# A change to a kernel

A Trainium2 kernel in raw Bass. Each change is traced through the code before it is run; then its result is given, and at the end why.

## The inputs

From the reference program:

~~~python
kernel_name = 'mk_vit_tower_postln_d1_tok_img768_r4_0dd60a'
~~~

The reference program's inputs, by name, type and shape:

~~~text
x: float32 [64, 224, 224, 3]
L0_tok_W: float32 [768, 192]
L0_tok_b: float32 [192]
L0_tok_class_token: float32 [192]
L0_tok_pos_emb: float32 [197, 192]
L0_attn_w_attn: float32 [192, 576]
L0_attn_b_attn: float32 [576]
L0_attn_w_proj: float32 [192, 192]
L0_attn_b_proj: float32 [192]
L0_ffn_Wg: float32 [192, 8]
L0_ffn_W1: float32 [8, 192, 1024]
L0_ffn_W2: float32 [8, 512, 192]
~~~

## The kernel

This version passes the check below. Parts that the changes do not touch are left out, as marked.

~~~python
from contextlib import ExitStack
import concourse.bass as bass
from concourse import mybir
F32 = mybir.dt.float32
F32R = mybir.dt.float32r
F16 = mybir.dt.float16
BF16 = mybir.dt.bfloat16
I32 = mybir.dt.int32
U32 = mybir.dt.uint32
ALU = mybir.AluOpType
ACT = mybir.ActivationFunctionType
AX = mybir.AxisListType
P = 128
B, T, C = 64, 197, 192
N = B * T
NH, HD = 12, 16
KT = 768 // P
C2 = C - P
CH = C // 2
NPAIR = B // 2
TI = T + 1
TP = 2 * TI
T1 = TI - P
STEPS = NH
NSTEP = NPAIR * STEPS
E, K2 = 8, 2
CX = E + C
# ... lines 28 to 42 left out
TILES = [(im, hf, im * TI + hf * P, T1 if hf else P) for im in range(2) for hf in range(2)]
REAL = [T - P if hf else P for _, hf, _, _ in TILES]
VW1 = CH + NH // 2
# ... lines 46 to 48 left out
PIECES = [
    (0, 3, "MX1", 1), (1, 1, "QK0", 0), (2, 1, "QK1", 1), (3, 4, "PR1", 0), (4, 1, "QK2", 1),
    (6, 2, "MX0", 0), (7, 2, "V0", 1), (8, 2, "V1", 0), (9, 3, "PR0", 1), (9, 4, "RT", 0),
    (10, 2, "V2", 1), (11, 2, "V3", 0),
# ... lines 53 to 58 left out
def uses(bank, stages, before=None):
    names = [n for _, _, n, _ in PIECES]
    upto = names.index(before) if before else len(names)
    return sum(1 for _, st, _, b in PIECES[:upto] if b == bank and st in stages)
def uses_before(i, bank):
    if isinstance(i, int):
        return sum(uses(bank, stages_of(n)) for n in range(i))
    return i * uses(bank, ALL) + (uses_before(FIRST, bank) - FIRST * uses(bank, ALL))
# ... lines 67 to 72 left out
        for par in range(2):
# ... lines 74 to 76 left out
def wait(eng, sem, value):
    if not (isinstance(value, int) and value <= 0):
        eng.wait_ge(sem, value)
class Words:
    def __init__(self, eng, words):
        self.eng, self.words, self.n = eng, words, 0
    def wait(self, *waits):
        for sem, value in waits:
            wait(self.eng, sem, value)
        self.n += 1
        w = self.words
        self.eng.tensor_tensor(w[:, self.n:self.n + 1], w[:, 0:1], w[:, 0:1], ALU.add)
def is_step(n):
    return not isinstance(n, int) or 0 <= n < NSTEP
class Banks:
    def __init__(self, i, stages, full, drained):
        self.i, self.stages, self.full, self.drained = i, stages, full, drained
        self.bank = {name: b for _, _, name, b in PIECES}
    def pieces(self, step):
        return [name for s, st, name, _ in PIECES if s == step and st in self.stages]
    def count(self, name):
        b = self.bank[name]
        return uses_before(self.i, b) + uses(b, self.stages, name)
    def wait_free(self, eng, name):
        wait(eng, self.drained[self.bank[name]], self.count(name))
    def wait_full(self, eng, name):
        wait(eng, self.full[self.bank[name]], self.count(name) + 1)
    def is_drained(self, name):
        return self.drained[self.bank[name]], self.count(name) + 1
    def wait_drained(self, eng, name):
        wait(eng, *self.is_drained(name))
class Chain:
    def __init__(self, eng, sem, base):
        self.eng, self.sem, self.base, self.n = eng, sem, base, 0
    def mark(self, ins):
        self.n += 1
        return ins.then_inc(self.sem, 1)
    def sync(self):
        wait(self.eng, *self.last())
# ... lines 116 to 120 left out
def attention_block(nc, d):
    with ExitStack() as ctx:
        def sb(name, shape, dt):
            return ctx.enter_context(nc.sbuf_tensor(name, shape, dt))
        def sem(name):
# ... lines 126 to 138 stand in the diff
        masks = sb("masks", [P, 4, P], BF16)
        identb, maskb, onesb, lowb = (masks[:, n, :] for n in range(4))
        iota8, kbase = sb("iota8", [P, E], F32), sb("kbase", [P, 4, K2], F32)
        valid, tid = sb("valid", [P, 4], F32), sb("tid", [P, 4], F32)
        half = sb("half", [P, 4], F32)
# ... lines 144 to 153 left out
        q = [sb(f"q{n}", [P, 2, 2, NH // 2, TI], F32R) for n in range(2)]
        k = [sb(f"k{n}", [P, 2, NH // 2, TI], F32R) for n in range(2)]
        vp = [sb(f"vp{n}", [P, KV], F32) for n in range(2)]
        wtok = vp[0][:, 0:KT * 2 * P].rearrange("p (a b) -> p a b", a=KT)
        raw = vp[1][:, 0:2 * WA]
        hres = [sb(f"hres{n}", [P, 4, CX], F32) for n in range(2)]
        rm = [sb(f"rm{n}", [P, 2, P], F32) for n in range(2)]
        nm = [sb(f"nm{n}", [P, TI], F32R) for n in range(2)]
# ... lines 162 to 168 stand in the diff
        pay = [sb(f"pay{n}", [P, 4, C + 4], F32) for n in range(2)]
        top = sb("top", [P, 4, E], F32)
        topi = sb("topi", [P, 4, E], U32)
        idf, rank, over, sl = (sb(n, [P, 4, K2], F32) for n in ("idf", "rank", "over", "sl"))
        slot = [sb(f"slot{n}", [P, 4, K2], I32) for n in range(2)]
# ... lines 174 to 177 left out
        shift = sb("shift", [P, 4], F32)
        dif, ex, den = (sb(n, [P, 4], F32) for n in ("dif", "ex", "den"))
        G = [ctx.enter_context(nc.psum_tensor(f"G{n}", [P, 512], F32)) for n in range(2)]
        Y = ctx.enter_context(nc.psum_tensor("Y", [P, 512], F32))
        EB = ctx.enter_context(nc.psum_tensor("EB", [P, 512], F32))
        S = [ctx.enter_context(nc.psum_tensor(f"S{n}", [P, 512], F32)) for n in range(2)]
        ST = [ctx.enter_context(nc.psum_tensor(f"ST{n}", [P, 512], F32)) for n in range(2)]
        s_w, s_const = sem("weights_loaded"), sem("constants_ready")
        s_whi, s_wsplit, s_set = sem("weights_hi"), sem("weights_split"), sem("buffers_set")
        s_blank, s_clear, s_yclear = sem("blank_ready"), sem("lists_cleared"), sem("results_cleared")
        s_bias, s_qset, s_vset = sem("bias_product"), sem("q_and_k_set"), sem("v_set")
        full = [sem("general0_full"), sem("general1_full")]
        drained = [sem("general0_drained"), sem("general1_drained")]
# ... lines 191 to 198 left out
        s_vc, s_pv = sem("v_copied"), sem("pv_done")
        s_yc, s_rd, s_ym = sem("y_copied"), sem("reciprocal_ready"), sem("y_ready")
        s_rb = [sem("reciprocal_spread0"), sem("reciprocal_spread1")]
        s_d3 = sem("vector_step3")
        s_var, s_rstd = sem("variance_ready"), sem("rstd_ready")
        s_dif, s_ex = sem("gate_difference"), sem("gate_exp")
        s_shift = sem("mean_shift")
        s_x1, s_slot = sem("x1_ready"), sem("slots_ready")
        s_st1 = [sem("x1_stored0"), sem("x1_stored1")]
        s_sc = [sem("rows_scattered0"), sem("rows_scattered1")]
        s_avg, s_wg, s_wpg = sem("gate_average"), sem("gate_centred"), sem("gate_folded")
        loads = [(wpt, "wpt"), (wg, "wg"), (bpc, "bpc"), (bqk, "bqk"), (bv, "bv"), (bp, "bp"), (postab, "pos"),
# ... lines 211 to 215 left out
        def body_at(i):
            return Banks(i, stages_of(i) if isinstance(i, int) else ALL, full, drained)
# ... lines 218 to 224 left out
            return par if back % 2 == 0 else 1 - par
        block = ctx.enter_context(nc.Block())
        @block.sync
        def _(sp):
# ... lines 229 to 235 stand in the diff
            sp.dma_start(x[:], d["xt"][1]).then_inc(s_x, 16)
            def store_qk(g, par, t):
                g.wait_drained(sp, f"QK{t}")
                for n, src in enumerate((qk_hi, qk_lo)):
                    dst = d["qk"][par, n, :, t * P:(t + 1) * P, :].rearrange("m p c -> p m c")
                    sp.dma_start(dst, src[t][:].bitcast(F32).rearrange("p (m c) -> p m c", m=2))\
                        .then_inc(s_qkw[par], 16)
            def spread_q(par, im):
                for b in range(2):
                    for c, hl in enumerate((0, 0, 1)):
                        row = 2 * HD * c + HD * b
                        src = d["qk"][par, hl, im, b * C // 2:(b + 1) * C // 2, :]
                        sp.dma_start(q[par][row:row + HD, im, b].bitcast(F32),
                                     src.rearrange("(p j) c -> p j c", p=HD)).then_inc(s_qkr[im][par], 16)
            def spread_k(par, im):
                for c, hl in enumerate((0, 1, 0)):
                    row = 2 * HD * c
                    src = d["qk"][par, hl, im, C:2 * C, :]
                    sp.dma_start(k[par][row:row + 2 * HD, im].bitcast(F32),
                                 src.rearrange("(p j) c -> p j c", p=2 * HD)).then_inc(s_qkr[im][par], 16)
            def body(i, turn, par, stages):
                g = body_at(i)
                for s in range(STEPS):
                    n = (i - 1) * STEPS + s
# ... lines 260 to 266 stand in the diff
                        sp.wait_ge(s_x1, p + 1)
                        for t, (im, hf, _, _) in enumerate(TILES):
                            sp.dma_start(d["x1"][bass.ds(p * (2 * T) + (im * T + hf * P), REAL[t]), :],
# ... lines 270 to 276 stand in the diff
                    if s == 9 and 1 in stages:
                        wait(sp, s_st, (i - 1) * STEPS)
                        spread_q(par, 1)
                    if s == 10 and 1 in stages:
                        spread_k(par, 1)
            run_bodies(sp, body)
            for par in range(2):
                sp.wait_ge(s_st1[par], NPAIR // 2 * 4 * 16)
        @block.gpsimd
        def _(pool):
# ... lines 287 to 300 left out
                x_rest(0, t)
            def body(i, turn, par, stages):
                for s in range(STEPS):
                    m = (i - 1) * STEPS + (s - LAG)
# ... lines 305 to 310 stand in the diff
                        pool.affine_select(out=p32[b][:, :, 0:P], in_=p32[b][:, :, 0:P],
                                           compare_op=ALU.is_ge, fill=0.0, base=0,
                                           pattern=[[0, 2], [1, P]], channel_multiplier=-1)\
                            .then_inc(s_mask, 1)
                        pool.affine_select(out=p32[b][0:T1, :, TI:TI + T1],
                                           in_=p32[b][0:T1, :, TI:TI + T1],
# ... lines 317 to 325 stand in the diff
                        pool.indirect_dma_start(
                            d["lists"][:, :],
                            bass.IndirectOffsetOnAxis(ap=slot[o][0:REAL[t], t, c:c + 1], axis=0),
                            pay[o][0:REAL[t], t, first:first + ROW], None,
                            bounds_check=NSLOT - 1, oob_is_err=False).then_inc(s_sc[o], 16)
                    if s < KT and "E" in stages:
                        x_rest(i + 1, s)
            run_bodies(pool, body)
            for par in range(2):
                pool.wait_ge(s_sc[par], NPAIR // 2 * 8 * 16)
        @block.scalar
        def _(act):
            act.wait_ge(s_blank, 2)
            act.wait_ge(s_w, 16 * (len(loads) + 3))
            act.activation(wtok_hi[:], wtok, ACT.Copy).then_inc(s_whi, 1)
            act.wait_ge(s_wg, 2)
            act.activation(wa_hi[:].rearrange("p a b -> p (a b)"), raw, ACT.Copy).then_inc(s_whi, 1)
            def x_round(p, t):
                act.activation(x_hi[:, t], x[:, t], ACT.Copy).then_inc(s_xhi, 1)
# ... lines 345 to 347 left out
            def clear(i, s):
                if isinstance(i, int) and i < 4 and s % 3 == 1:
# ... lines 350 to 352 left out
                    src = blank[:, n % K2].rearrange("p t c -> p (t c)")
                    act.dma_start(dst, repeat(src, SEG // P // TRIES)).then_inc(s_clear, 16)
                if isinstance(i, int) and i in (4, 5) and s % 3 == 1:
# ... lines 356 to 359 left out
            def body(i, turn, par, stages):
                g = body_at(i)
                for s in range(STEPS):
                    m = (i - 1) * STEPS + (s - LAG)
                    if s % 3 == 2 and is_step((i - 1) * STEPS + (s - 1) - LAG_PV):
                        im, j, back = value_step(s - 1)
                        grp = j // 3
                        u = (i - back) * 4 + (im * 2 + grp)
                        wait(act, s_ym, u - 1)
                        act.wait_ge(s_pv, (i - 1) * STEPS + (s - LAG_PV))
                        act.activation(ysb[0:VW1, grp, :], Y[0:VW1, 0:TI], ACT.Copy).then_inc(s_yc, 1)
                    if is_step(m):
                        b = s % 3
                        act.wait_ge(s_st, m + 1)
                        wait(act, s_pv, m - 2)
                        act.activation(p32[b][:, :, 0:TI], ST[0][:, 0:TP].rearrange("p (h c) -> p h c", h=2),
                                       ACT.Exp, scale=SCALE)
                        act.activation(p32[b][0:T1, :, TI:TI + T1],
                                       ST[1][0:T1, 0:2 * T1].rearrange("p (h c) -> p h c", h=2),
                                       ACT.Exp, scale=SCALE).then_inc(s_exp, 1)
                    if s % 3 == 0 and is_step((i - 1) * STEPS + (s - 2) - LAG_PV):
                        im, j, back = value_step(s - 2)
                        grp = j // 3
                        u = (i - back) * 4 + (im * 2 + grp)
                        act.wait_ge(s_rd, u + 1)
                        src = rd[CH:VW1, grp, :].unsqueeze(1).broadcast_to([NH // 2, HD, TI])
                        act.dma_start(rb[:, grp, :], src).then_inc(s_rb[grp], 16)
                    if s == 0 and 1 in stages:
                        if not isinstance(i, int) or i >= 2:
                            body_at(i - 1).wait_drained(act, "V3")
                        for t in range(2):
                            act.wait_ge(s_ed, i * 2 + (t + 1))
                            act.activation((h0_hi, h1)[t][par][:], ht[t][:], ACT.Copy).then_inc(s_hhi, 1)
                    for name in g.pieces(s):
                        src = G[g.bank[name]]
                        if name[:2] == "QK":
                            t = int(name[2:])
                            if t == 0:
                                wait(act, s_qkw[1 - par], (turn + par) * (QW * 16))
                            g.wait_full(act, name)
                            act.activation(qk_hi[t][:], src[:, 0:TP], ACT.Identity,
                                           bias=bqk[:, t:t + 1]).then_inc(s_qkhi, 1)
                        elif name[:2] == "MX":
                            im = int(name[2])
                            g.wait_full(act, name)
                            wait(act, s_nmd[im], (i - 2 if im else i - 1) * 16)
                            act.activation(nm[im][0:NH, :], src[0:NH, 0:TI], ACT.Copy)\
                                .then_inc(drained[g.bank[name]], 1)
# ... lines 408 to 411 left out
                        elif name[0] == "V":
                            t = int(name[1])
                            im, hf, _, rows = TILES[t]
                            g.wait_full(act, name)
                            if t < 2:
                                wait(act, s_pv, (i - 2) * STEPS + 6)
                            else:
                                wait(act, s_pv, (i - 2) * STEPS + 12)
                            dst = bass.AP(vp[im], hf * NH * VW1,
# ... lines 421 to 432 stand in the diff
                        if s == 7:
                            ins.then_inc(s_x1, 1)
                    if s < KT and "E" in stages:
                        if s == 0:
# ... lines 437 to 439 left out
                    if s == 8 and "E" in stages and (not isinstance(i, int) or i + 2 < NPAIR):
# ... lines 441 to 447 left out
        def _(pe):
            pe.wait_ge(s_w, 16 * (len(loads) + 3))
            pe.wait_ge(s_set, SETS)
            for f in range(2):
                mm = pe.matmul(G[0][:, 0:E], share[:], wg[:, f, :], start=(f == 0), stop=(f == 1))
            mm.then_inc(s_avg, 1)
            pe.wait_ge(s_wg, 2)
            for h in range(2):
                for f in range(2):
                    mm = pe.matmul(G[1][0:CH, h * E:(h + 1) * E], wpt[:, f, h * CH:(h + 1) * CH], wgc[:, f, :],
                                   start=(f == 0), stop=(f == 1))
# ... lines 459 to 465 stand in the diff
            pe.wait_ge(s_wsplit, 1)
            def five(out, lhs, rhs):
                for n in range(5):
                    mm = pe.matmul(out, lhs[n], rhs[n], start=(n == 0), stop=(n == 4))
                return mm
            def embed(p, ft, k0):
                if ft == 0:
                    pe.wait_ge(s_xlo, p * KT + (k0 + 2))
                if k0 == 0:
                    wait(pe, s_ed, p * 2 + ft)
                w = slice(ft * P, (ft + 1) * P)
# ... lines 477 to 485 left out
            def turned_scores(im, j, qt, kt):
                rows = slice(0, ROWS_QK + 1)
                pe.matmul(ST[0][:, 0:TP], kt[rows, im, j, 0:P], qt[rows, im, :, j, :],
                          start=True, stop=True)
                return pe.matmul(ST[1][0:T1, 0:2 * T1], kt[rows, im, j, P:TI], qt[rows, im, :, j, P:TI],
                                 start=True, stop=True)
            def scores(im, j, qt, kt):
                rows = slice(0, ROWS_QK)
                for b in range(2):
                    pe.matmul(S[1][0:T1, b * TI:(b + 1) * TI], qt[rows, im, b, j, P:TI],
# ... lines 496 to 499 left out
                own = S[1][0:T1, 0:TP].rearrange("p (h c) -> p h c", h=2)[:, :, P:TI]
                return pe.matmul(own, identb[0:T1, 0:T1], repeat(maskb[0:T1, 0:T1], 2), start=False, stop=True)
            def values(im, j, b):
                for hh in range(2):
# ... lines 504 to 506 left out
                    pe.matmul(Y[0:VW1, 0:TI], v0, p32[b][:, hh, 0:TI],
                              start=(h % 6 == 0), stop=False)
                    mm = pe.matmul(Y[0:VW1, P:TI], v1, p32[b][0:T1, hh, TI:TI + T1],
                                   start=False, stop=(h % 6 == 5))
                return mm
            def body(i, turn, par, stages):
                g = body_at(i)
                for s in range(STEPS):
                    n = (i - 1) * STEPS + s
                    if is_step(n - LAG):
                        im, j, back = score_step(s)
                        pr = parity(par, back)
                        if j == 0:
                            pe.wait_ge(s_nmd[im], (i - back + 1) * 16)
                        wait(pe, s_exp, n - LAG)
# ... lines 522 to 528 stand in the diff
                    if is_step(n - LAG_PV):
                        im, j, back = value_step(s)
                        m = n - LAG_PV
                        if j % 3 == 0:
                            wait(pe, s_yc, (i - back) * 4 + (im * 2 + j // 3))
                        if j == 0:
                            pe.wait_ge(s_vset, 2)
                            pe.wait_ge(s_vc, (i - back) * 4 + (2 * im + 2))
                        pe.wait_ge(s_mask, m * 2 + 2)
                        values(im, j, (s + 1) % 3).then_inc(s_pv, 1)
                    for name in g.pieces(s):
                        b = g.bank[name]
                        if name[:2] == "MX":
# ... lines 542 to 544 left out
                            pe.transpose(G[b][:, 0:P], rm[im][:, 0, :], ident[:])
                            pe.transpose(G[b][:, P:TI], rm[im][0:T1, 1, :], ident[0:T1, 0:T1])\
                                .then_inc(full[b], 1)
                        elif name[:2] == "QK":
# ... lines 549 to 552 left out
                            w = slice(t * P, (t + 1) * P)
                            five(G[b][:, 0:TP],
# ... lines 555 to 558 left out
                        elif name[0] == "V":
                            t, hp = int(name[1]), 1 - par
                            g.wait_free(pe, name)
                            _, _, col, rows = TILES[t]
                            c = slice(col, col + rows)
                            w, v = slice(2 * C, WA), slice(2 * C, 3 * C + E)
                            out, outv = G[b][0:rows, 0:C + CX], G[b][0:rows, 0:CX]
# ... lines 566 to 570 left out
                                .then_inc(full[b], 1)
                        elif name[:2] == "PR":
                            im = int(name[2])
                            pe.wait_ge(s_ym, (i - (3 if im else 2)) * 4 + (2 * im + 2))
                            g.wait_free(pe, name)
# ... lines 576 to 583 stand in the diff
                            pe.wait_ge(s_dif, i - 2)
                            g.wait_free(pe, name)
                            w = 4 * K2 * E
                            pe.matmul(G[b][:, 0:w], onesb, acc[:, 0:4].rearrange("p a b -> p (a b)"),
                                      start=True, stop=False)
                            pe.matmul(G[b][:, 0:w], lowb, ohb[:].rearrange("p a b -> p (a b)"),
                                      start=False, stop=True)
                            pe.matmul(G[b][:, w:w + K2 * E], onesb, acc[:, 4], start=True, stop=True)\
                                .then_inc(full[b], 1)
                    if "E" in stages and s in EMBED:
                        embed(i + 1, *EMBED[s])
            run_bodies(pe, body)
        @block.vector
        def _(dve):
            for n in range(2):
                dve.memset(q[n][:].bitcast(F32), 0.0).then_inc(s_qset, 1)
# ... lines 600 to 605 stand in the diff
            dve.tensor_copy(bps[:], bpc[:].unsqueeze(2).broadcast_to([CH, 2, P])).then_inc(s_const, 1)
            dve.wait_ge(s_avg, 1)
            gates = raw.rearrange("p (a b) -> p a b", a=2)[:, :, 3 * C:3 * C + E]
# ... lines 609 to 615 stand in the diff
            dve.tensor_tensor(wa_lo[:].rearrange("p a b -> p (a b)"), raw,
# ... lines 617 to 623 stand in the diff
            dve.wait_ge(s_vset, 2)
            for n in range(2):
                dve.memset(bass.AP(vp[n], CH, [[KV, P], [6 * VW1, 4], [VW1 + 1, 6]]), 1.0).then_inc(s_vset, 1)
# ... lines 627 to 633 stand in the diff
                dve.scalar_tensor_tensor(
                    out=ht[t][:].rearrange("p (a b) -> p a b", a=2),
                    in0=EB[:, 0:TP].rearrange("p (a b) -> p a b", a=2),
                    scalar=1.0 / 255.0, in1=repeat(addend[:, t], 2),
                    op0=ALU.mult, op1=ALU.add).then_inc(s_ed, 1)
            embedded(0, 0)
            embedded(0, 1)
            def body(i, turn, par, stages):
                g = body_at(i)
                p = i - 3
                ch = Chain(dve, s_d3, p * D3)
                pb = pay[1 - par]
                for s in range(STEPS):
                    n = (i - 1) * STEPS + s
                    if 2 in stages:
                        im, j = s // 6, s % 6
                        if j == 0:
                            if im:
                                wait(dve, s_nmd[1], (i - 2) * 16)
                            else:
                                wait(dve, s_nmd[0], (i - 1) * 16)
# ... lines 655 to 657 left out
                                          AX.X, ALU.max, negate=True)
                        dve.tensor_reduce(rm[im][0:T1, 1, j:j + 7:6],
                                          S[1][0:T1, 0:TP].rearrange("p (h c) -> p h c", h=2),
                                          AX.X, ALU.max, negate=True).then_inc(s_m, 1)
                    if s % 3 == 2 and is_step(n - LAG_PV - 4):
# ... lines 663 to 669 stand in the diff
                        grp = j // 3
                        u = (i - back) * 4 + (im * 2 + grp)
                        wait(dve, s_ym, u - 1)
                        dve.wait_ge(s_yc, u + 1)
                        dve.reciprocal(rd[CH:VW1, grp, :], ysb[CH:VW1, grp, :])\
                            .then_inc(s_rd, 1)
                    if s == 0 and 1 in stages:
# ... lines 677 to 682 left out
                    for name in g.pieces(s):
                        b = g.bank[name]
                        src = G[b]
                        if name[:2] == "QK":
                            t = int(name[2])
                            dve.wait_ge(s_qkhi, i * 3 + (t + 1))
                            dve.scalar_tensor_tensor(
# ... lines 690 to 704 stand in the diff
                                rows = TILES[t][3]
                                ins = dve.tensor_tensor(r[0:rows, t, :],
                                                        src[0:rows, hf * CX:(hf + 1) * CX],
                                                        hr[0:rows, t, :], ALU.add)
                            ins.then_inc(drained[b], 1)
                            if name == "PR1":
                                body_at(i - 1).wait_drained(dve, "PR0")
                                g.wait_drained(dve, "PR1")
                                for t in range(4):
                                    ins = dve.bn_stats(stats[:, t, :], r[:, t, E:])
                                ch.mark(ins)
                                words.wait(ch.last())
                                for t in range(4):
# ... lines 718 to 723 stand in the diff
                            g.wait_full(dve, name)
                            w = 4 * K2 * E
                            ch.mark(dve.tensor_tensor(
                                pos[:], src[:, 0:w].rearrange("p (a b) -> p a b", a=4),
                                repeat(carry[:], 4), ALU.add))
                            ch.sync()
                            dve.tensor_tensor(carry[:], src[:, w:w + K2 * E], carry[:], ALU.add)\
                                .then_inc(drained[b], 1)
                            ch.mark(dve.tensor_tensor(po[:], pos[:], ohb[:], ALU.mult))
                            ch.sync()
                            ch.mark(dve.tensor_reduce(
                                rank[:], po[:].rearrange("p a (b c) -> p a b c", b=K2), AX.X, ALU.add))
                            ch.mark(dve.scalar_tensor_tensor(
                                out=sl[:], in0=idf[:], scalar=float(K2 * SEG), in1=kbase[:],
                                op0=ALU.mult, op1=ALU.add))
                    if s == 6 and 4 in stages:
                        words.wait(ch.last())
                        for t in range(4):
                            ins = dve.max(top[:, t, :], r[:, t, 0:E])
                        ch.mark(ins)
                        words.wait(ch.last())
                        for t in range(4):
                            ins = dve.max_index(topi[:, t, :], top[:, t, :], r[:, t, 0:E])
                        ch.mark(ins)
                    if s == 7 and 4 in stages:
                        ch.sync()
                        ch.mark(dve.tensor_copy(idf[:], topi[:, :, 0:K2]))
                        ch.sync()
                        ch.mark(dve.tensor_tensor(
                            oh[:], iota8[:].unsqueeze(1).unsqueeze(1).broadcast_to([P, 4, K2, E]),
                            idf[:].unsqueeze(3).broadcast_to([P, 4, K2, E]), ALU.is_equal))
                        ch.sync()
                        ch.mark(dve.tensor_tensor(
                            ohb[:], oh[:].rearrange("p a b c -> p a (b c)"),
                            valid[:].unsqueeze(2).broadcast_to([P, 4, K2 * E]), ALU.mult))
                        ch.sync()
                        for t in range(4):
                            ch.mark(dve.tensor_tensor(acc[:, t + 1], acc[:, t], ohb[:, t], ALU.add))
# ... lines 762 to 770 stand in the diff
                        ch.mark(dve.tensor_tensor(sl[:], sl[:], rank[:], ALU.add))
                        ch.sync()
                        ch.mark(dve.tensor_tensor(slot[o][:], sl[:], over[:], ALU.add))
                        dve.wait_ge(s_ex, p + 1)
                        ch.mark(dve.tensor_scalar(den[:], ex[:], 1.0, None, ALU.add))
                        ch.sync()
                        ch.mark(dve.reciprocal(pb[:, :, C + 2], den[:]))
                        ch.mark(dve.tensor_copy(pb[:, :, C + 3], tid[:]))
                        ch.mark(dve.tensor_scalar(pb[:, :, 1], tid[:], float(N), None, ALU.add))
                        ch.sync()
                        ch.mark(dve.tensor_scalar(tid[:], tid[:], float(2 * T), None, ALU.add))
                        dve.tensor_tensor(pb[:, :, 0], ex[:], pb[:, :, C + 2], ALU.mult)\
                            .then_inc(s_slot, 1)
# ... lines 784 to 797 stand in the diff
def expert_block(nc, d):
    CPE = K2 * SEG // TILE3
    NC2 = 2 * CPE
    W1C = 2 * 2 * HID
    with ExitStack() as ctx:
        def sb(name, shape, dt):
            return ctx.enter_context(nc.sbuf_tensor(name, shape, dt))
        def sem(name):
            return ctx.enter_context(nc.semaphore(name))
# ... lines 807 to 812 left out
        rows = [sb(f"rows{n}", [P, 3, ROW], F32) for n in range(2)]
# ... lines 814 to 841 left out
        def weight_piece(j):
            if j < 8:
                w = W1C // 8
                return slice(j * w, (j + 1) * w), (j // 4, slice(j % 4 * w, (j % 4 + 1) * w))
            m = (j - 8) * (HM // 2)
            return slice(W1C + m * C, W1C + (m + HM // 2) * C), slice(m, m + HM // 2)
        def parts(j, e):
            cols, to = weight_piece(j)
            src = raw[e][:, cols]
            if j < 8:
                return src, w1_hi[e][:, to[0], to[1]], w1_lo[e][:, to[0], to[1]]
            return src.rearrange("p (m c) -> p m c", c=C), w2[e][:, to, 0, :], w2[e][:, to, 1, :]
        block = ctx.enter_context(nc.Block())
        @block.sync
        def _(sp):
            sp.dma_start(ident[:], d["ident"]).then_inc(s_id, 16)
            for e in range(2):
                sp.dma_start(raw[e][:], d["wexp"][e]).then_inc(s_raw[e], 16)
            chunk_rows = d["lists"].rearrange("(n p t) c -> n p t c", p=P, t=3)
            with loop(sp, 0, E // 2) as it:
                for cc in range(NC2):
                    if cc < 2:
                        sp.wait_ge(s_split, it * NC2 + cc if cc else it * NC2)
                    else:
                        sp.wait_ge(s_split, it * NC2 + (cc - 1))
                    sp.dma_start(rows[cc % 2][:], chunk_rows[it * NC2 + cc])\
                        .then_inc(s_rows[cc % 2], 16)
                    if cc % CPE == 2:
                        e = cc // CPE
                        sp.wait_ge(s_wlo, it * 20 + 10 * (e + 1))
                        sp.dma_start(raw[e][:], d["wexp"][it * 2 + (e + 2)]).then_inc(s_raw[e], 16)
        @block.gpsimd
        def _(pool):
# ... lines 875 to 878 left out
            for j in range(10):
                src, hi, _ = parts(j, 0)
                pool.tensor_copy(hi, src).then_inc(s_whi, 1)
            def scatter(it, cc, t):
                n = 3 * cc + t
                words.wait((s_yout, it * (3 * NC2) + (n + 1)))
# ... lines 885 to 889 left out
            def columns_twice(it, cc):
                q, (x0, _, _) = cc % 2, layout(cc)
                words.wait((s_rows[q], it * (NC2 // 2 * 16) + 16 * (cc // 2 + 1)),
# ... lines 893 to 896 left out
            with loop(pool, 0, E // 2) as it:
                columns_twice(it, 0)
                for cc in range(NC2):
# ... lines 900 to 904 left out
                    words.wait((s_ug, it * (4 * NC2) + 4 * cc))
                    src, hi, _ = parts(j, e)
                    pool.tensor_copy(hi, src).then_inc(s_whi, 1)
# ... lines 908 to 915 left out
        def _(pe):
# ... lines 917 to 926 left out
            def first(it, cc, m):
# ... lines 928 to 936 left out
                for bank, c in ((GT[m % 2], HID + m * P), (UP[m % 2], m * P)):
                    w = slice(c, c + P)
                    for k, (a, b) in enumerate(((w1_hi[e][:, 0, w], x0_hi[q]), (w1_hi[e][:, 0, w], x0_lo[q]),
                                                (w1_lo[e][:, 0, w], x0_hi[q]), (w1_hi[e][:, 1, w], x1[q]),
                                                (w1_lo[e][:, 1, w], x1[q]))):
                        mm = pe.matmul(bank[:, 0:TILE3], a, b[:], start=(k == 0), stop=(k == 4))
                mm.then_inc(s_ug, 1)
            def second(it, cc, t):
# ... lines 945 to 951 left out
                c = slice(t * P, (t + 1) * P)
# ... lines 953 to 976 left out
        def _(act):
            def rows_hi(it, cc):
                act.wait_ge(s_xt, it * NC2 + (cc + 1))
                act.activation(x0_hi[cc % 2][:], XT[0][:, 0:TILE3], ACT.Copy).then_inc(s_xhi, 1)
                act.activation(x1[cc % 2][:], XT[1][:, 0:TILE3], ACT.Copy).then_inc(s_xhi, 1)
            def y_lo(it, cc, t):
                n = 3 * cc + t
                act.wait_ge(s_y, it * (3 * NC2) + (n + 1))
                act.activation(ylo[n % 2][:], Y[n % 2][:, C:2 * C], ACT.Copy,
                               scale=wt[cc % 4][:, t:t + 1]).then_inc(s_ylo, 1)
            def hidden_hi(it, cc, m):
                act.wait_ge(s_a, it * (4 * NC2) + (4 * cc + m + 1))
                act.activation(a_hi[cc % 2][:, m], a32[m % 2][:], ACT.Copy).then_inc(s_ahi, 1)
# ... lines 990 to 1005 left out
        def _(dve):
            def split_piece(k, j, e):
                dve.wait_ge(s_whi, k)
                src, hi, lo = parts(j, e)
                dve.tensor_tensor(lo, src, hi.bitcast(F32), ALU.subtract).then_inc(s_wlo, 1)
# ... lines 1011 to 1027 left out
            def y_out(it, cc, t):
# ... lines 1029 to 1032 left out
                dve.scalar_tensor_tensor(out=yout[q][:], in0=Y[n % 2][:, 0:C], scalar=wt[cc % 4][:, t:t + 1],
                                         in1=ylo[n % 2][:], op0=ALU.mult, op1=ALU.add).then_inc(s_yout, 1)
# ... lines 1035 to 1038 left out
            with loop(dve, 0, E // 2) as it:
                rows_lo(it, 0)
                for cc in range(NC2):
                    for m in range(HM):
                        dve.wait_ge(s_alo, it * (4 * NC2) + max(4 * cc + m - 1, 0))
                        dve.wait_ge(s_gate, it * (4 * NC2) + (4 * cc + m + 1))
                        dve.tensor_tensor(a32[m % 2][:], UP[m % 2][:, 0:TILE3], gate[m % 2][:], ALU.mult)\
# ... lines 1046 to 1056 left out
def last_block(nc, d, out):
    TPP = 6
    NB = 4
# ... lines 1060 to 1064 left out
    with ExitStack() as ctx:
        def sb(name, shape, dt):
            return ctx.enter_context(nc.sbuf_tensor(name, shape, dt))
        def sem(name):
            return ctx.enter_context(nc.semaphore(name))
# ... lines 1070 to 1072 left out
        mv = [sb(f"t_mv{n}", [P, TPP, 2], F32) for n in range(NB)]
        var, rstd, shift = ([sb(f"t_{name}_{n}", [P, TPP], F32) for n in range(NB)]
                            for name in ("var", "rstd", "shift"))
# ... lines 1076 to 1079 left out
        s_stat, s_mv, s_var, s_rstd = sem("t_stats"), sem("t_mean"), sem("t_variance"), sem("t_rstd")
        s_shift, s_o = sem("t_shift"), sem("t_out_ready")
# ... lines 1082 to 1097 left out
        def _(sp):
            def body(c, turn, q, rows, t):
                wait(sp, s_o, c - (NB - 1))
                for dst, v, ap, f in ((a, x_v, d["x1"], 0), (y0, y0_v, d["y"], 0), (y1, y1_v, d["y"], N)):
                    src = v[c] if rows == P else rest(ap, f)
                    sp.dma_start(dst[q][0:rows, 0:t, :], src).then_inc(s_in[q], 16)
            chunks(sp, body)
        @block.gpsimd
        def _(pool):
# ... lines 1107 to 1109 left out
            def power(c, q, rows, t):
                pool.wait_ge(s_var, c + 1)
                wait(pool, s_o, c - (NB - 1))
                pool.tensor_tensor(rstd[q][0:rows, 0:t], var[q][0:rows, 0:t], half[0:rows, 0:t],
                                   ALU.pow).then_inc(s_rstd, 1)
            def body(c, turn, q, rows, t):
                pool.wait_ge(s_in[q], (turn + 1) * 48)
                pool.tensor_tensor(a[q][0:rows, 0:t], a[q][0:rows, 0:t], y0[q][0:rows, 0:t],
                                   ALU.add).then_inc(s_sum, 1)
                if not isinstance(c, int) or c:
# ... lines 1120 to 1123 left out
        def _(dve):
            words = Words(dve, word_v)
            dve.wait_ge(s_half, 2)
            def turned_mean(c, q, rows, t):
                dve.wait_ge(s_rstd, c + 1)
                dve.scalar_tensor_tensor(out=shift[q][0:rows, 0:t], in0=mv[q][0:rows, 0:t, 0], scalar=-1.0,
                                         in1=rstd[q][0:rows, 0:t], op0=ALU.mult, op1=ALU.mult)\
                    .then_inc(s_shift, 1)
            def body(c, turn, q, rows, t):
                dve.wait_ge(s_sum, c + 1)
                dve.tensor_tensor(a[q][0:rows, 0:t], a[q][0:rows, 0:t], y1[q][0:rows, 0:t],
                                  ALU.add).then_inc(s_all, 1)
# ... lines 1136 to 1139 left out
                if not isinstance(c, int) or c:
                    turned_mean(c - 1, (q - 1) % NB, P, TPP)
                words.wait((s_stat, c + 1), (s_o, c - (NB - 1)))
                for n in range(t):
                    ins = dve.bn_aggr(mv[q][0:rows, n, :], stats[q][0:rows, n, :])
                ins.then_inc(s_mv, 1)
                dve.wait_ge(s_mv, c + 1)
                dve.tensor_scalar(var[q][0:rows, 0:t], mv[q][0:rows, 0:t, 1], EPS, None, ALU.add)\
# ... lines 1148 to 1151 left out
        def _(act):
            def body(c, turn, q, rows, t):
                wait(act, s_st[q], turn * 16)
                act.wait_ge(s_shift, c + 1)
                for n in range(t):
                    ins = act.activation(o[q][0:rows, n, :], a[q][0:rows, n, :], ACT.Identity,
                                         bias=shift[q][0:rows, n:n + 1], scale=rstd[q][0:rows, n:n + 1])
# ... lines 1159 to 1165 left out
def build(nc, d, out):
    d = dict(d)
    d["qk"] = nc.dram_tensor("qk_features", [2, 2, 2, 2 * C, TI], F32).ap()
# ... lines 1169 to 1174 left out
def kernel(x, L0_tok_W, L0_tok_b, L0_tok_class_token, L0_tok_pos_emb, L0_attn_w_attn,
# ... lines 1176 to 1184 left out
    xt = np.zeros((NPAIR, P, KT, 2, TI), f32)
# ... lines 1186 to 1191 left out
    def halves(w):
        return w.reshape(2, CH, -1).transpose(1, 0, 2)
# ... lines 1194 to 1198 left out
    ins["wp"] = halves(np.asarray(L0_attn_w_proj))
    ins["wpt"] = halves(np.asarray(L0_attn_w_proj).T)
    ins["bqk"] = ba[:2 * C].reshape(3, P).T
    ins["bv"] = ba[2 * C:].reshape(2, CH).T
    bp = np.asarray(L0_attn_b_proj)
    ins["bpc"] = bp.reshape(2, CH).T
    ins["bp"] = np.broadcast_to(np.concatenate([np.zeros(E, f32), bp]), (P, CX))
    def image_columns(t):
        full = np.zeros((C, TI), f32)
# ... lines 1208 to 1226 left out
    ins["tid"] = np.stack([im * T + hf * P + n for im, hf, _, _ in TILES], axis=1).astype(f32)
# ... lines 1228 to 1237 left out
~~~

## The check

Each version is built for the chip and then run in the instruction-level simulator with its race detector on. The run must end, and the outputs must be finite and agree with the reference within bounds. A version can fail by a data race, a semaphore race, a deadlock, NaN or inf, wrong values, a read of memory that it has not written, or a refusal by the build. The simulator fills memory that was never written with NaN and refuses most reads of bytes that still belong to an earlier tile.

## Change 1, to the kernel above

~~~diff
--- before.py
+++ after.py
@@ -126,13 +126,13 @@
             return ctx.enter_context(nc.semaphore(name))
         wtok_hi, wtok_lo = (sb(n, [P, KT, 2 * P], F32R) for n in ("wtok_hi", "wtok_lo"))
         wa_hi, wa_lo = sb("wa_hi", [P, 2, WA], F32R), sb("wa_lo", [P, 2, WA], F32R)
-        wp, wpt = sb("wp", [CH, 2, CX], F32), sb("wp_turned", [CH, 2, C], F32)
+        wp, wpt = sb("wp", [CH + 1, 2, CX], F32), sb("wp_turned", [CH, 2, C], F32)
         wg, wgc = sb("wg", [CH, 2, E], F32), sb("wg_centred", [CH, 2, E], F32)
         share, bpc = sb("share", [CH, P], F32), sb("bp_columns", [CH, 2], F32)
         bps = sb("bp_wide", [CH, 2, P], F32)
         bqk, bv = sb("bqk", [P, 3], F32), sb("bv", [CH, 2], F32)
         bvs = sb("bv_columns", [CH, 2, P], F32)
-        bp, bres = sb("bp", [P, CX], F32), sb("bres", [P, CX], F32)
+        bp = sb("bp", [P, CX], F32)
         postab, biastab = sb("postab", [P, 2, TI], F32), sb("biastab", [P, 2, TI], F32)
         addend = sb("addend", [P, 2, TI], F32)
         ident = sb("ident", [P, P], F32)
@@ -162,7 +162,7 @@
         p32 = [sb(f"p32_{n}", [P, 2, TI + T1], F32) for n in range(3)]
         ysb = sb("ysb", [P, 2, TI], F32)
         rd, rb = sb("rd", [P, 2, TI], F32), sb("rb", [CH, 2, TI], F32)
-        y = [sb(f"y{n}", [CH, 2, TI], F32) for n in range(2)]
+        y = [sb(f"y{n}", [CH + 1, 2, TI], F32) for n in range(2)]
         r = sb("r", [P, 4, CX], F32)
         stats, mv = sb("stats", [P, 4, 6], F32), sb("mv", [P, 4, 2], F32)
         rstd = sb("rstd", [P, 4], F32)
@@ -229,7 +229,7 @@
             sp.dma_start(wtok, d["wtok"]).then_inc(s_w, 16)
             sp.dma_start(raw, d["raw"]).then_inc(s_w, 16)
             sp.dma_start(x[:], d["xt"][0]).then_inc(s_x, 16)
-            sp.dma_start(wp[:, :, E:], d["wp"]).then_inc(s_w, 16)
+            sp.dma_start(wp[0:CH, :, E:], d["wp"]).then_inc(s_w, 16)
             for dst, name in loads:
                 sp.dma_start(dst[:], d[name]).then_inc(s_w, 16)
             sp.wait_ge(s_xlo, KT)
@@ -260,7 +260,7 @@
                     if 1 in stages and s in (2, 3, 5):
                         if s == 2:
                             wait(sp, s_s, (i - 1) * STEPS)
-                            sp.wait_ge(s_qset, 3)
+                            sp.wait_ge(s_qset, 5)
                         store_qk(g, par, (2, 3, 5).index(s))
                     if s == 8 and 4 in stages:
                         p, po_ = i - 3, 1 - par
@@ -270,7 +270,7 @@
                                          pay[po_][0:REAL[t], t, 2:2 + C]).then_inc(s_st1[po_], 16)
                     if s == 7 and 1 in stages:
                         wait(sp, s_st, (i - 2) * STEPS + 6)
-                        sp.wait_ge(s_qset, 3)
+                        sp.wait_ge(s_qset, 5)
                         sp.wait_ge(s_qkw[par], (turn + 1) * (QW * 16))
                         spread_q(par, 0)
                         spread_k(par, 0)
@@ -305,6 +305,9 @@
                     if s == 4 and 4 in stages:
                         pool.wait_ge(s_var, i - 2)
                         pool.tensor_tensor(rstd[:], rstd[:], half[:], ALU.pow).then_inc(s_rstd, 1)
+                        pool.wait_ge(s_rstd, i - 2)
+                        wait(pool, s_x1, i - 3)
+                        pool.tensor_tensor(shift[:], mv[:, :, 0], rstd[:], ALU.mult).then_inc(s_shift, 1)
                     if is_step(m):
                         b = s % 3
                         words.wait((s_exp, m + 1))
@@ -317,9 +320,9 @@
                                            compare_op=ALU.is_ge, fill=0.0, base=0,
                                            pattern=[[0, 2], [1, T1]], channel_multiplier=-1)\
                             .then_inc(s_mask, 1)
-                    if s < 8 and 5 in stages:
-                        p, o = i - 4, par
-                        t, c = s // 2, s % 2
+                    if s % 3 != 2 and 5 in stages:
+                        p, o, n = i - 4, par, s // 3 * 2 + s % 3
+                        t, c = n // 2, n % 2
                         if s == 0:
                             words.wait((s_clear, 16 * LISTS), (s_slot, p + 1))
                         first = 2 if c == 0 else 0
@@ -421,12 +424,21 @@
                                           [[KV, rows], [6 * VW1, 2], [VW1 + HD, 6], [1, HD]])
                             act.activation(dst, src[0:rows, 0:C].rearrange("p (g h e) -> p g h e", g=2, h=6),
                                            ACT.Copy).then_inc(s_vc, 1)
+                            if 4 in stages:
+                                g.wait_drained(act, "PR1")
+                            act.activation(hres[1 - par][0:rows, t, :], src[0:rows, C:C + CX], ACT.Copy)\
+                                .then_inc(drained[g.bank[name]], 1)
                         elif name == "RT":
                             act.wait_ge(s_dif, i - 2)
                             act.activation(ex[:], dif[:], ACT.Exp).then_inc(s_ex, 1)
                     if s in (6, 7) and 4 in stages:
                         o = 1 - par
-                        act.wait_ge(s_shift, i - 2)
+                        if s == 6:
+                            act.wait_ge(s_shift, i - 2)
+                            if not isinstance(i, int) or i >= 5:
+                                done = turn - 2 + par
+                                act.wait_ge(s_st1[o], done * 4 * 16)
+                                act.wait_ge(s_sc[o], done * 8 * 16)
                         for t in (0, 1) if s == 6 else (2, 3):
                             ins = act.activation(pay[o][:, t, 2:2 + C], r[:, t, E:], ACT.Identity,
                                                  bias=shift[:, t:t + 1], scale=rstd[:, t:t + 1])
@@ -459,7 +471,7 @@
             mm.then_inc(s_wpg, 1)
             pe.wait_ge(s_const, 4)
             for f in range(2):
-                pe.matmul(G[1][:, 0:CX], bvs[:, f, :], wp[:, f, :], start=(f == 0), stop=False)
+                pe.matmul(G[1][:, 0:CX], bvs[:, f, :], wp[0:CH, f, :], start=(f == 0), stop=False)
             for f in range(2):
                 mm = pe.matmul(G[1][:, 0:E], bps[:, f, :], wgc[:, f, :], start=False, stop=(f == 1))
             mm.then_inc(s_bias, 1)
@@ -522,7 +534,7 @@
                         turned_scores(im, j, q[pr], k[pr]).then_inc(s_st, 1)
                     if 2 in stages:
                         if s % 6 == 0:
-                            pe.wait_ge(s_qset, 3)
+                            pe.wait_ge(s_qset, 5)
                             pe.wait_ge(s_qkr[s // 6][1 - par], (turn + par) * (QR * 16))
                         wait(pe, s_m, n)
                         scores(s // 6, s % 6, q[1 - par], k[1 - par]).then_inc(s_s, 1)
@@ -576,8 +588,9 @@
                             for hf in range(2):
                                 rows, col = T1 if hf else P, hf * P
                                 for f in range(2):
+                                    feat = slice(0, CH + 1 - f)
                                     mm = pe.matmul(G[b][0:rows, hf * CX:(hf + 1) * CX],
-                                                   y[im][:, f, col:col + rows], wp[:, f, :],
+                                                   y[im][feat, f, col:col + rows], wp[feat, f, :],
                                                    start=(f == 0), stop=(f == 1))
                             mm.then_inc(full[b], 1)
                         elif name == "RT":
@@ -600,6 +613,8 @@
             for n in range(2):
                 ins = dve.memset(k[n][ROWS_QK:ROWS_QK + 1].bitcast(F32), 1.0)
             ins.then_inc(s_qset, 1)
+            for n in range(2):
+                dve.memset(y[n][CH:CH + 1, 0, :], 1.0).then_inc(s_qset, 1)
             dve.wait_ge(s_w, 16 * (len(loads) + 3))
             dve.tensor_tensor(addend[:], postab[:], biastab[:], ALU.add).then_inc(s_const, 1)
             dve.tensor_copy(bvs[:], bv[:].unsqueeze(2).broadcast_to([CH, 2, P])).then_inc(s_const, 1)
@@ -609,7 +624,7 @@
             dve.tensor_tensor(gates, gates, repeat(G[0][:, 0:E], 2), ALU.subtract).then_inc(s_wg, 1)
             dve.tensor_tensor(wgc[:], wg[:], repeat(G[0][0:CH, 0:E], 2), ALU.subtract).then_inc(s_wg, 1)
             dve.wait_ge(s_wpg, 1)
-            dve.tensor_copy(wp[:, :, 0:E], G[1][0:CH, 0:2 * E].rearrange("p (a b) -> p a b", a=2))\
+            dve.tensor_copy(wp[0:CH, :, 0:E], G[1][0:CH, 0:2 * E].rearrange("p (a b) -> p a b", a=2))\
                 .then_inc(s_const, 1)
             dve.wait_ge(s_whi, 2)
             dve.tensor_tensor(wtok_lo[:], wtok, wtok_hi[:].bitcast(F32), ALU.subtract)
@@ -617,7 +632,7 @@
                               wa_hi[:].rearrange("p a b -> p (a b)").bitcast(F32), ALU.subtract)\
                 .then_inc(s_wsplit, 1)
             dve.wait_ge(s_bias, 1)
-            dve.tensor_tensor(bres[:], G[1][:, 0:CX], bp[:], ALU.add).then_inc(s_const, 1)
+            dve.tensor_tensor(wp[CH:CH + 1, 0, :], G[1][CH:CH + 1, 0:CX], bp[CH:CH + 1], ALU.add).then_inc(s_const, 1)
             dve.wait_ge(s_wsplit, 1)
             for n in range(2):
                 dve.memset(vp[n][:], 0.0).then_inc(s_vset, 1)
@@ -627,7 +642,7 @@
             dve.wait_ge(s_set, SETS)
             dve.wait_ge(s_const, 5)
             words = Words(dve, word_v)
-            D3 = 24
+            D3 = 25
             def embedded(p, t):
                 dve.wait_ge(s_ef, p * 2 + (t + 1))
                 wait(dve, s_hlo, p * 2)
@@ -663,7 +678,7 @@
                         im, j, back = value_step(s - 4)
                         grp = j // 3
                         dve.wait_ge(s_rb[grp], ((i - back) * 2 + (im + 1)) * 16)
-                        dve.tensor_tensor(y[im][:, grp, :], ysb[0:CH, grp, :], rb[:, grp, :],
+                        dve.tensor_tensor(y[im][0:CH, grp, :], ysb[0:CH, grp, :], rb[:, grp, :],
                                           ALU.mult).then_inc(s_ym, 1)
                     if s % 3 == 2 and is_step(n - LAG_PV - 1):
                         im, j, back = value_step(s - 1)
@@ -690,15 +705,11 @@
                                 out=qk_lo[t][:], in0=src[:, 0:TP], scalar=bqk[:, t:t + 1],
                                 in1=qk_hi[t][:].bitcast(F32), op0=ALU.add, op1=ALU.subtract)\
                                 .then_inc(drained[b], 1)
-                        elif name[0] == "V":
-                            t = int(name[1])
-                            dve.wait_ge(s_vc, (i - 1) * 4 + (t + 1))
-                            rows = TILES[t][3]
-                            dve.tensor_tensor(hres[1 - par][0:rows, t, :], src[0:rows, C:C + CX],
-                                              bres[0:rows, :], ALU.add).then_inc(drained[b], 1)
                         elif name[:2] == "PR":
                             im = int(name[2])
                             hr = hres[1 - par if im else par]
+                            body_at(i - (2 if im else 1)).wait_drained(dve, "V3" if im else "V1")
+                            body_at(i - (2 if im else 1)).wait_drained(dve, "V2" if im else "V0")
                             g.wait_full(dve, name)
                             for hf in range(2):
                                 t = 2 * im + hf
@@ -718,6 +729,7 @@
                                     ins = dve.bn_aggr(mv[:, t, :], stats[:, t, :])
                                 ch.mark(ins)
                                 ch.sync()
+                                ch.mark(dve.tensor_scalar(mv[:, :, 0], mv[:, :, 0], -1.0, None, ALU.mult))
                                 dve.tensor_scalar(rstd[:], mv[:, :, 1], EPS, None, ALU.add)\
                                     .then_inc(s_var, 1)
                         elif name == "RT":
@@ -762,9 +774,14 @@
                             ch.sync()
                         ch.mark(dve.tensor_tensor(dif[:], top[:, :, 1], top[:, :, 0], ALU.subtract))
                         ch.sync()
+                        dve.wait_ge(s_rstd, p + 1)
                         dve.tensor_tensor(dif[:], dif[:], rstd[:], ALU.mult).then_inc(s_dif, 1)
                     if s == 10 and 4 in stages:
                         o = 1 - par
+                        if not isinstance(i, int) or p >= 2:
+                            done = turn - 2 + par
+                            dve.wait_ge(s_st1[o], done * 4 * 16)
+                            dve.wait_ge(s_sc[o], done * 8 * 16)
                         ch.sync()
                         ch.mark(dve.tensor_scalar(over[:], rank[:], float(CAP), FAR,
                                                   ALU.is_ge, ALU.mult))
@@ -784,14 +801,6 @@
                         assert ch.n == D3, ch.n
                     if s == 8 and "E" in stages:
                         embedded(i + 1, 0)
-                    if s == 5 and 4 in stages:
-                        if not isinstance(i, int) or p >= 2:
-                            done = turn - 2 + par
-                            dve.wait_ge(s_st1[1 - par], done * 4 * 16)
-                            dve.wait_ge(s_sc[1 - par], done * 8 * 16)
-                        dve.wait_ge(s_rstd, p + 1)
-                        dve.scalar_tensor_tensor(out=shift[:], in0=mv[:, :, 0], scalar=-1.0, in1=rstd[:],
-                                                 op0=ALU.mult, op1=ALU.mult).then_inc(s_shift, 1)
                 if "E" in stages:
                     embedded(i + 1, 1)
             run_bodies(dve, body)
~~~

### Trace

1. The diff in order:
 - `wp` and each `y[n]` grow to 97 partitions. `bres` goes.
 - The `wp` load, the bias matmul and the gate copy take rows 0:CH.
 - Four `s_qset` waits go from 3 to 5, and two memsets of `y[n][CH:CH+1, 0, :]` increment it.
 - Pool computes `shift` from `mv` and `rstd` at step 4.
 - Scatters move to steps with `s % 3 != 2`.
 - ACT, not DVE, copies `hres` and drains the V pieces, after a PR1 wait.
 - ACT waits on `s_st1`/`s_sc` at step 6; DVE does so at step 10. DVE's step-5 block goes.
 - The PR matmul takes 97 rows for f=0 and 96 for f=1.
 - DVE writes the bias into `wp[CH:CH+1, 0, :]`, waits for V drains in PR, negates `mv[:, :, 0]`, and waits on `s_rstd` before `dif`. `D3` becomes 25.

2. Operands of the bias row. `CH` is 96, so the memset and the row write start at partition 96, a quadrant start. `wp[CH:CH+1, 0, :]` takes G[1] row 96 as its one PSUM input and `bp[CH:CH+1]` as its one SBUF input. The bias matmul writes all 128 rows of `G[1][:, 0:CX]`, since `bvs` has 128 columns, and `bp` is loaded [P, CX]. DVE waits on `s_bias`. Every row is the same broadcast bias, so row 96 is right.

3. Is any unwritten byte read through row 96? `feat = slice(0, CH + 1 - f)` gives 97 rows for f=0 and 96 for f=1. Row 96 of `y` and `wp` is read only at f=0. Memset covers all TI columns of y there, and the bias write covers all CX columns of wp, gate columns included. The 1·bias term equals what `bres` added earlier; it is added once, because only f=0 carries it.

4. Is PE ordered behind those writes? `s_qset` gets 2 from q, 1 from k and 2 from y: 5, all by DVE, and PE waits for 5 at stage 2, long before any PR. For `wp` row 96, PE itself waits only for `s_const` 4. However, DVE executes `dve.wait_ge(s_const, 5)` before its bodies, and PR waits on `s_ym`, which DVE increments later. The order is transitive and closes.

5. RAW on `hres`. PIECES tuples read (step, stage, name, bank): PR1 is step 3, bank 0; V0 step 7, bank 1; V1 step 8, bank 0; PR0 step 9, bank 1; RT bank 0; V2 bank 1; V3 bank 0. PR0 in body i serves pair i-2, whose V0/V1 ran in body i-1; PR1 serves pair i-3, from body i-2. The new waits name exactly those bodies and pieces. With loop i, `body_at(i - 2)` counts under ALL, which is right only if that body has every stage. Bodies 4 and 5 occur as ints in `i in (4, 5)`, and p = i-4 makes body 4 full. A loop from 6 therefore reaches back only to full bodies. The definition of FIRST is left out; the printed int cases agree with this.

6. WAR on `hres`. In body i, ACT writes `hres[1 - par]` for pair i-1 over pair i-3. Tiles 2 and 3 were read by PR1 in body i at step 3, and ACT waits for PR1 drained. Tiles 0 and 1 were read by PR0 in body i-1, bank 1; PE's `wait_free` for V0 covers every earlier use of bank 1, and ACT waits for V0 full. For i=1 and 2, stage 4 is absent and both slots are fresh. Each V piece still increments `drained` once, and the next piece in that bank cannot fill before it.

7. What went with DVE's V block? Its `s_vc` wait held DVE behind ACT. Could PR0 at step 9 now overwrite `r` tiles 0 and 1 while ACT reads them at steps 6 and 7? At step 8 DVE waits `s_yc, u + 1`, which ACT posts at its step 8, after the pay activations; ScalarE is strict FIFO in the Trainium skill's engine descriptions. In the last body with PR0, i=33, the index is 384+8-12=380 with LAG_PV=11, the value the V waits and the y timing imply. That is below 384, so the wait is present.

8. Pool's shift. DVE negates `mv[:, :, 0]` after `ch.sync()`, then posts `s_var` from a later DVE instruction; Pool waits `s_var, i - 2`. `s_rstd` reaches i-2 by Pool's own pow, which it waits on as the skill's note on consecutive Pool instructions demands. Old `shift` is protected by `s_x1 >= i-3`, the previous body's count. The operands are all SBUF [P, 4].

9. `s_rstd` is posted before Pool reads `mv`. Could the next body's `bn_aggr` overwrite `mv` during that read? ACT waits `s_shift` at step 6, then posts `s_yc` at step 8, and DVE waits for it at step 8. The next `bn_aggr` is at step 3 of a later body. In body 34, where those steps run out, no `bn_aggr` follows. This closes. `rstd` closes the same way.

10. `pay` and `slot`. In body i, `o = 1 - par` was last used by pair i-5, scattered in body i-1. ACT waits before its first pay write at step 6, and DVE before `slot` and `pb` writes at step 10. `done` is the old expression under an equal condition (i>=5 is p>=2). Scatter n runs 0,1 / 2,3 / 4,5 / 6,7 at steps 0,1,3,4,6,7,9,10: eight as before. The next increments on those semaphores follow ACT's pay and `s_ex`, hence follow both waits.

11. Deadlock? ACT step 7 needs DVE's PR1 from step 3; ACT step 6 needs Pool step 4, which needs DVE step 3; scatters come from body i-1. None of these needs ACT beyond step 6. `D3` rises by the one added mark, and the removed shift carried none.

12. Weighing: the riskiest new access is ACT's write of `hres` beside DVE's reads, closed by `g.wait_drained(act, "PR1")` and the two V waits in PR. No fault is met in the printed lines; what remains is the unseen FIRST. The forecast is a pass.

Verdict before the run: it passes the check (chance of passing: 86 in 100).

### Result

The version passed the check. It also gave the right result on a Trainium2 chip.

## Why change 1 passed

A near version failed with a data race:

~~~text
RaceCondition: Single-core race (core 0)
READ(rstd) without proper synchronization with prior op WRITE(rstd) which is Pool instruction #1675, but this READ is only synchronized with Pool instructions through #1670.
Prior Instruction I-1479 :  PL TensorTensor wait:S[variance_ready]>=31 out=[dt.float32@rstd_set:[[4, 128], [1, 4]]] in=[dt.float32@rstd_set:[[4, 128], [1, 4]], dt.float32@half_set:[[4, 128], [1, 4]]] op=AluOpType.pow  update:S[rstd_ready]++1
[cut]
~~~

From that version to this one:

~~~diff
--- before.py
+++ after.py
@@ -775,4 +775,5 @@
                         ch.mark(dve.tensor_tensor(dif[:], top[:, :, 1], top[:, :, 0], ALU.subtract))
                         ch.sync()
+                        dve.wait_ge(s_rstd, p + 1)
                         dve.tensor_tensor(dif[:], dif[:], rstd[:], ALU.mult).then_inc(s_dif, 1)
                     if s == 10 and 4 in stages:
~~~

The easiest place to break is a wait that the change removes. In the old kernel DVE's step-5 block held `dve.wait_ge(s_rstd, p + 1)` for its own `shift` computation. That wait also covered the later step-7 line `dve.tensor_tensor(dif[:], dif[:], rstd[:], ALU.mult)`. The change moves `shift` to Pool and deletes the block.

DVE itself writes the unpowered `rstd` and posts `s_var`, but Pool's `pow` overwrites it in place. DVE's `ch.sync()` orders only its own chain, so it says nothing about Pool. The line that keeps the read right is the added `dve.wait_ge(s_rstd, p + 1)` just before it. With p = i-3 it asks for i-2, the count Pool's `pow` of body i reaches.

The near version lacks exactly that line. Its message names a READ of `rstd` not synchronized with Pool's write: Pool instruction #1675, against ordering only through #1670. It prints that write as the `pow` I-1479, which waits `S[variance_ready]>=31` and updates `rstd_ready`. The message cuts off the reader; `dif` is the likely one, since the only differing line guards it. The deciding rule, that engines run unsynchronized without a semaphore, is in the Trainium skill. The version passed the simulator and was also right on the chip.

The trace in hindsight. No step tests the wait that decided it: step 1 lists it, step 9 treats only overwrites of `rstd`, and step 11 looks at the removed shift's marks. The result settles the doubt about FIRST for this check.

False in step 1: "Four `s_qset` waits"; three change. Step 8: the skill's note "demands" the `s_rstd` wait; it concerns partitions another core wrote, while both instructions here use the same partitions. Step 10: "hence follow both waits"; SP's `s_st1` stores wait for `s_x1`, which follows ACT's wait but not DVE's at step 10. Step 7: ACT does not read `r` tiles 0 and 1 "at steps 6 and 7"; it reads them at step 6 and tiles 2 and 3 at step 7. Its LAG_PV=11 is inferred from the waits, since the line that sets it is left out.

To carry over. When a block moves to another engine and takes its wait along, list the later reads on the old engine that relied on that wait, and check that each has its own, above all where the buffer is rewritten in place elsewhere.
